# A change to a kernel

A Trainium2 kernel in raw Bass. Each change is traced through the code before it is run; then its result is given, and at the end why.

## The inputs

From the reference program:

~~~python
kernel_name = 'mk_adaln_d1_jaxref_r8_1d4467'
~~~

The reference program's inputs, by name, type and shape:

~~~text
L0_attn_x: float32 [4, 512, 128]
L0_attn_Wq: float32 [128, 128]
L0_attn_bq: float32 [128]
L0_attn_Wk: float32 [128, 128]
L0_attn_bk: float32 [128]
L0_attn_Wv: float32 [128, 128]
L0_attn_bv: float32 [128]
L0_attn_Wmix: float32 [128, 128]
L0_attn_bmix: float32 [128]
L0_ffn_in_proj_w: float32 [4, 384, 128]
L0_ffn_in_proj_b: float32 [4, 384]
L0_ffn_out_proj_w: float32 [4, 128, 128]
L0_ffn_out_proj_b: float32 [4, 128]
L0_ffn_ln1_w: float32 [4, 128]
L0_ffn_ln1_b: float32 [4, 128]
L0_ffn_lin1_w: float32 [4, 512, 128]
L0_ffn_lin1_b: float32 [4, 512]
L0_ffn_lin2_w: float32 [4, 128, 512]
L0_ffn_lin2_b: float32 [4, 128]
L0_ffn_ln2_w: float32 [4, 128]
L0_ffn_ln2_b: float32 [4, 128]
L0_ffn_gate_w: float32 [4, 128]
L0_ffn_gate_b: float32 [4]
L0_c: float32 [4, 128]
L0_wmod: float32 [128, 768]
~~~

## The kernel

This version passes the check below. Parts that the changes do not touch are left out, as marked.

~~~python
from contextlib import ExitStack
import concourse.bass as bass
from concourse import mybir
F32 = mybir.dt.float32
BF16 = mybir.dt.bfloat16
I32 = mybir.dt.int32
ALU = mybir.AluOpType
ACT = mybir.ActivationFunctionType
AX = mybir.AxisListType
P = 128
NB, S, D = 4, 512, 128
HD = 8
T = S // P
NE, TOPK, FF = 4, 2, 512
FC = FF // P
NQ = 4
NJ = 4
PARTS = 3
KROWS = PARTS * PARTS * HD
KALL = KROWS + PARTS
VW = 16
TICKS = NQ * T
PBUF = 4
RING = 3
EPS = 1e-5
SCALE = HD ** -0.5
MASKED = -1e30
NA = NB
NU = NA + NB * TOPK
W_IN, W_POST = 3 * D + 2, D + FF + FC * D + FC + 3
DMA = 16
def kind(u):
    return "A" if u < NA else "B"
ATTN_ITEMS = [
# ... lines 35 to 37 left out
PREP_ITEMS = {
    "A": [
        (0, 1, "loadA"), (0, 2, "ln1a"), (1, 0, "ln1b"), (1, 0, "nm1"), (1, 2, "hT-"), (1, 2, "hT"),
        (3, 0, "q-"), (3, 0, "q"), (3, 2, "q2"), (3, 2, "scrq"), (4, 0, "k-"), (4, 0, "k"), (4, 2, "k2"),
        (5, 0, "v-"), (5, 0, "v"), (6, 0, "scrk"),
    ],
    "B": [
        (0, 1, "loadB"), (2, 0, "q-"), (2, 0, "q"), (2, 2, "q2"), (2, 2, "scrq"), (2, 3, "k-"),
        (2, 3, "k"), (3, 1, "k2"), (3, 1, "scrk"), (4, 0, "v-"), (4, 0, "v"),
# ... lines 47 to 52 left out
POST_ITEMS = {
# ... lines 54 to 67 left out
TENSOR_ORDER = (("T0",), ("T1", "S0", "S1", "T2", "P"), ("S2",), ("T3", "S3"))
PIECES = {"out": 4}
PV_SLOT = 1
MISC = ("off0", "off1", "off2", "off3", "hT", "q", "k", "v", "O0", "O1", "aT", "opA", "opB", "h2T",
        "gate", "x1T", "ff0", "ff1", "ff2", "ff3", "out")
class Body:
    def __init__(self, first, count, misc_base):
        self.first, self.count, self.misc_base = first, count, misc_base
        u = first
        self.steps = kind(u) if 0 <= u < NU else None
# ... lines 78 to 87 left out
        self.misc = [n for _, _, n in self.items if n in MISC]
        users = [n for _, _, n in self.items if n.rstrip("-") in MISC]
        assert all(users[i + 1] == n[:-1] for i, n in enumerate(users) if n[-1] == "-"), users
    def at(self, u):
        self.u = u
        self.misc_now = self.misc_base + (u - self.first) * len(self.misc)
        return self
    def misc_use(self, name):
        return self.misc_now + self.misc.index(name)
def bodies():
    out, base = [], 0
    for first, count in ((-1, 1), (0, 1), (1, 1), (2, 1), (3, 1), (4, 1), (5, 1), (6, NU - 7), (NU - 1, 1), (NU, 1)):
        out.append(Body(first, count, base))
        base += count * len(out[-1].misc)
    return out
def walk(eng, slot_step, item, pv_step):
    def emit(b):
        for tick in range(TICKS):
            for slot in range(NJ):
                slot_step(b, tick, slot)
                if slot == PV_SLOT:
                    pv_step(b, tick)
                for t, c, name in b.items:
                    if (t, c) == (tick, slot):
                        item(b, name)
# ... lines 113 to 118 left out
def adaln_kernel(nc, x, w_attn, cols_attn, row_attn, w_exp, rows_exp, gate_wT, gate_b, cT, wmod, out):
    ctx = ExitStack()
    with ctx:
        def sb(name, shape, dt=F32):
            return ctx.enter_context(nc.sbuf_tensor(name, shape, dt))
        def pb(name, shape, dt=F32):
            return ctx.enter_context(nc.psum_tensor(name, shape, dt))
        def sem(name):
            return ctx.enter_context(nc.semaphore(name))
        kstk = sb("kstk", [P, NQ * NJ, S], BF16)
        qstk = sb("qstk", [P, NQ * NJ, S], BF16)
# ... lines 130 to 135 left out
        q_f = sb("q_f", [P, S])
        k_f = sb("k_f", [P, S])
        q_r = sb("q_r", [P, S])
        k_r = sb("k_r", [P, S])
        q_parts = sb("q_parts", [P, PARTS, S], BF16)
        k_parts = sb("k_parts", [P, PARTS, S], BF16)
        row_max = sb("row_max", [P, 2, T, NJ])
        max_r = sb("max_r", [P, 2, T, NJ])
        max_parts = sb("max_parts", [P, 2, T, PARTS, NJ], BF16)
        off_rows = sb("off_rows", [PARTS * NJ, 2, S], BF16)
# ... lines 146 to 189 left out
        before = sb("before", [P, NE, NE])
# ... lines 191 to 214 left out
        zeros = sb("zeros", [P, P])
        ones_row = sb("ones_row", [P, D])
        id_f = sb("id_f", [P, P])
        id_b = sb("id_b", [P, P], BF16)
        mask_q = sb("mask_q", [P, P], BF16)
        mask_k = sb("mask_k", [P, P], BF16)
        neg = sb("neg", [P, P], BF16)
        st_ps = pb("st_ps", [P, RING, S])
        s_ps = pb("s_ps", [P, RING, S])
        pv_ps = pb("pv_ps", [P, S])
        misc = pb("misc", [P, S])
        misc_b = misc[:, :].bitcast(BF16)
        misc_t = misc[:, :].rearrange("p (t d) -> p t d", t=T)
        stk_shape = [NQ * NJ, PARTS, PARTS, HD, S]
        q_dram = nc.dram_tensor("q_scratch", stk_shape, BF16).ap()
        k_dram = nc.dram_tensor("k_scratch", stk_shape, BF16).ap()
        mod_dram = nc.dram_tensor("mod_scratch", [NB, 6 * D], F32).ap()
        h2_dram = nc.dram_tensor("h2_scratch", [NB, S, D], F32).ap()
        h2T_dram = nc.dram_tensor("h2T_scratch", [NB, P, S], F32).ap()
        def hidden_bank(b, c):
            if b.steps:
                return misc[:, :]
            return st_ps[:, c, :] if c < RING else s_ps[:, c - RING, :]
        def tokens(a):
            return a.rearrange("(t p) d -> p t d", p=P)
        q_rows = q_dram.rearrange("(gp j sub) a i d n -> gp sub (a i d) j n", gp=2, j=NJ)
        k_rows = k_dram.rearrange("(gp j sub) a i d n -> gp sub (a i d) j n", gp=2, j=NJ)
        consts_in = sem("consts_in")
        cmod_in = sem("cmod_in")
        consts_made = sem("consts_made")
        ones_made = sem("ones_made")
        setup_chain = sem("setup_chain")
        setup_pool = sem("setup_pool")
# ... lines 248 to 256 left out
        max_done = sem("max_done")
        parts_ready = sem("parts_ready")
        parts_chain = sem("parts_chain")
        off_in = [sem(f"off{g}_in") for g in range(NQ)]
# ... lines 261 to 263 left out
        misc_free = sem("misc_free")
# ... lines 265 to 272 left out
        rest_ready = {n: sem(f"{n}_rest_ready") for n in "qk"}
        part_ready = {n: sem(f"{n}_part_ready") for n in "qk"}
        split = {n: sem(f"{n}_split") for n in "qk"}
        scr_out = sem("scr_out")
        stk_in = [sem(f"stk{g}_in") for g in range(NQ)]
# ... lines 278 to 296 left out
        a_out = sem("a_out")
# ... lines 298 to 300 left out
        LOADS = {"pa": 1, "pb": 2, "qa": 2, "qb": 4, "a_out": 3, "const": 5, "scr": 2 * PARTS * PARTS}
        block = ctx.enter_context(nc.Block())
        def wait(eng, s, value, bare=False):
            if isinstance(value, int):
                if value > 0:
                    eng.wait_ge(s, value)
                return
            if bare or eng.engine == nc.sync.engine:
                value = eng.to_reg(value)
                true_since_setup, n = {nc.sync.engine: (mod_out, DMA), nc.gpsimd.engine: (consts_made, 1),
                                       nc.vector.engine: (silu_exp, 1)}[eng.engine]
                eng.wait_ge(true_since_setup, n)
            eng.wait_ge(s, value)
        def over_tiles(row):
            return row.unsqueeze(1).to_broadcast([P, T, D])
        class Chain:
            def __init__(self, eng, s, per, unit):
                self.eng, self.s, self.per, self.base, self.n = eng, s, per, unit * per, 0
            def link(self, ins, bare_next=False):
                self.n += 1
                ins.then_inc(self.s, 1)
                wait(self.eng, self.s, self.base + self.n, bare_next)
            def end(self):
                assert self.n == self.per, (self.n, self.per)
        @block.sync
        def _(sp):
# ... lines 327 to 334 left out
            def store_modulation():
                sp.wait_ge(mod_made, 1)
                sp.dma_start(mod_dram, mod4[:, :, :].rearrange("b m d -> b (m d)")).then_inc(mod_out, DMA)
            def slot_step(b, tick, slot):
                pass
            def pv_step(b, tick):
                pass
            def load_stack(v, g):
                wait(sp, st_full, (v - 1) * NJ * TICKS + NJ * T * (g + 1))
                wait(sp, s_full, (v - 1) * NJ * TICKS + NJ * T * (g + 1))
                for dst, src in ((qstk, q_rows), (kstk, k_rows)):
                    sp.dma_start(dst[0:KROWS, NJ * g:NJ * g + NJ, :], src[g // 2, g % 2]).then_inc(stk_in[g], DMA)
            def load_off(b, v, g, name):
                wait(sp, misc_free, b.misc_use(name) + 1)
                sp.dma_start(qstk[KROWS:KALL, NJ * g:NJ * g + NJ, :], off_rows[:, g % 2, :]).then_inc(off_in[g], DMA)
            def part_made(b, name, i):
                if i == 0:
                    wait(sp, misc_free, b.misc_use(name) + 1)
                else:
                    wait(sp, (part_ready if i == 1 else split)[name], b.u + 2)
            def item(b, name):
# ... lines 356 to 371 left out
                elif name == "loadB":
                    w = u + 1 - NA
                    wait(sp, sel_ready, w // TOPK + 1)
                    wait(sp, a_out, (w // TOPK + 1) * LOADS["a_out"] * DMA)
                    e = sp.value_load(nsel[0:1, bass.ds(w, 1)], min_val=0, max_val=NE - 1)
                    wait(sp, vpad_ready, (w + NA) * NQ - 1)
                    sp.dma_start(h_T[:, :], h2T_dram[w // TOPK]).then_inc(pb_in, DMA)
                    sp.dma_start(w_in[:, :], w_exp[e, :, 0:W_IN]).then_inc(pb_in, DMA)
                elif name == "scrq":
                    v = u + 1
                    for g in range(NQ):
                        wait(sp, stk_in[g], v * 2 * DMA)
                    for i in range(PARTS):
                        part_made(b, "q", i)
                        for a in range(PARTS):
                            sp.dma_start(q_dram[:, a, i], q_parts[:, i, :]).then_inc(scr_out, DMA)
                    if b.first < 0:
                        store_modulation()
                elif name == "scrk":
                    v = u + 1
                    for a in range(PARTS):
                        part_made(b, "k", a)
                        for i in range(PARTS):
                            sp.dma_start(k_dram[:, a, i], k_parts[:, a, :]).then_inc(scr_out, DMA)
                    wait(sp, scr_out, (v + 1) * LOADS["scr"] * DMA)
                elif name == "loadPA":
                    v = u - 1
# ... lines 399 to 420 left out
                elif name == "h2T":
# ... lines 422 to 426 left out
                    wait(sp, h2_ready, v + 1)
                    sp.dma_start(tokens(h2_dram[v]), h2[:, :, :]).then_inc(a_out, DMA)
                elif name == "nm4":
                    w = u - 1 - NA
# ... lines 431 to 435 left out
        def _(pool):
            chain = Chain(pool, setup_pool, 7, 0)
# ... lines 438 to 440 left out
            chain.link(nc.gpsimd.affine_select(out=id_f[:, :], in_=id_f[:, :], compare_op=ALU.not_equal, fill=1.0,
                                               base=0, pattern=[[-1, P]], channel_multiplier=1))
            chain.link(nc.gpsimd.tensor_copy(id_b[:, :], id_f[:, :]))
            chain.link(nc.gpsimd.affine_select(out=neg[:, :], in_=zeros[:, :], compare_op=ALU.is_ge, fill=MASKED,
                                               base=0, pattern=[[-1, P]], channel_multiplier=1))
            chain.link(nc.gpsimd.tensor_copy(mask_q[:, :], neg[:, :]))
            chain.link(nc.gpsimd.affine_select(out=mask_k[:, :], in_=zeros[:, :], compare_op=ALU.is_ge, fill=MASKED,
                                               base=0, pattern=[[1, P]], channel_multiplier=-1))
            chain.end()
            nc.gpsimd.memset(minus_half[:, :], -0.5).then_inc(consts_made, 1)
            pool.wait_ge(consts_made, 1)
            def slot_step(b, tick, slot):
                pass
            def pv_step(b, tick):
                pass
            pool_tt = nc.gpsimd.tensor_tensor
            def power(i, unit):
                pool.wait_ge(var_ready[i], unit + 1)
                nc.gpsimd.tensor_tensor(rstd0[:, i, :], var_e[:, i, :], minus_half[:, :], ALU.pow)\
                  .then_inc(pow_ready[i], 1)
            def place_v(v, g):
                gp, sub = g // 2, g % 2
                wait(pool, pv_done, (v - 1) * TICKS + T * (g + 1), bare=True)
                nc.gpsimd.tensor_copy(
                    vpad[:, :, g, :, sub * VW:sub * VW + HD],
                    v_sb[:, :, :].rearrange("p k (gp j sub d) -> p k gp j sub d", gp=2, j=NJ, sub=2)[:, :, gp, :, sub, :],
                ).then_inc(vpad_ready, 1)
            def item(b, name):
# ... lines 469 to 477 left out
                elif name in ("q", "k"):
                    full, rest, parts = (q_f, q_r, q_parts) if name == "q" else (k_f, k_r, k_parts)
                    wait(pool, misc_free, b.misc_use(name) + 1)
                    pool_tt(rest[:, :], full[:, :], parts[:, 0, :], ALU.subtract).then_inc(rest_ready[name], 1)
                elif name in ("q2", "k2"):
                    rest, parts = (q_r, q_parts) if name == "q2" else (k_r, k_parts)
                    wait(pool, part_ready[name[0]], u + 2)
                    pool_tt(parts[:, 2, :], rest[:, :], parts[:, 1, :], ALU.subtract).then_inc(split[name[0]], 1)
                elif name == "preA":
                    pool.wait_ge(qa_in, u * LOADS["qa"] * DMA)
                    c = Chain(pool, pre_chain, 1, u - 1)
                    c.link(pool_tt(row_t[:, :], row_a[:, :], mod_post[:, 0, :], ALU.mult))
                    pool_tt(x_pre[:, :, :], x_post[:, :, :], over_tiles(row_t[:, :]), ALU.add).then_inc(pre_ready["A"], 1)
                elif name == "nm2":
                    n = u - 1
                    wait(pool, a_out, n * LOADS["a_out"] * DMA)
                    c = Chain(pool, h2_chain, 2, n)
                    c.link(pool_tt(row_w[:, :], mod_post[:, 2, :], ones_row[:, :], ALU.add))
# ... lines 496 to 531 left out
        def _(act):
            act.wait_ge(cmod_in, 2 * DMA)
            nc.scalar.activation(c_e[:, :], c_T[:, :], ACT.Exp, scale=-1.0).then_inc(silu_exp, 1)
            def slot_step(b, tick, slot):
                if not b.steps:
                    return
                n = b.u * NJ * TICKS + NJ * tick + slot
                key = tick % T
                lo = key * P if b.steps == "A" else 0
                act.wait_ge(st_full, n + 1)
                if slot == 0:
                    wait(act, pv_done, b.u * TICKS + tick - (PBUF - 1))
                nc.scalar.activation(probs[:, tick % PBUF, slot, lo:S], st_ps[:, (NJ * tick + slot) % RING, lo:S],
                                     ACT.Exp, scale=SCALE).then_inc(exp_done, 1)
            def pv_step(b, tick):
                gp = {8: 0, 0: 1}.get(tick)
                if gp is None or (gp == 0 and not b.steps) or (gp == 1 and not b.post):
                    return
                unit = b.u if gp == 0 else b.u - 1
                act.wait_ge(pv_done, unit * TICKS + 8 * (gp + 1))
                nc.scalar.activation(att_u[:, gp, :], pv_ps[:, :], ACT.Copy).then_inc(ev_done, 1)
            def normalise(i, unit, dst, src):
                act.wait_ge(rstd_ready[i], unit + 1)
                for t in range(T):
                    ins = nc.scalar.activation(dst[:, t, :], src[:, t, :], ACT.Identity, bias=shift[:, i, t:t + 1],
                                               scale=rstd[:, i, t:t + 1])
                ins.then_inc(norm_ready[i], 1)
            def copy_off(b, v, g, name):
                act.wait_ge(misc_full, b.misc_use(name) + 1)
                wait(act, off_in[(g - 2) % NQ], (v + (g >= 2)) * DMA)
                nc.scalar.activation(off_rows[:, g % 2, :], misc_b[0:PARTS * NJ, 0:S], ACT.Copy).then_inc(misc_free, 1)
            def item(b, name):
# ... lines 564 to 579 left out
                elif name == "hT":
                    act.wait_ge(misc_full, b.misc_use(name) + 1)
                    ca, sa = mod_cols[:, 1, bass.ds(u + 1, 1)], mod_cols[:, 0, bass.ds(u + 1, 1)]
                    nc.scalar.activation(h_T[:, :], misc[:, :], ACT.Identity, bias=sa, scale=ca).then_inc(misc_free, 1)
                elif name in ("q", "k"):
                    act.wait_ge(misc_full, b.misc_use(name) + 1)
                    col = 0 if name == "q" else 1
                    bias = cols_a[:, col:col + 1] if b.prep == "A" else w_in[:, 3 * D + col:3 * D + col + 1]
                    full, parts = (q_f, q_parts) if name == "q" else (k_f, k_parts)
                    nc.scalar.activation(full[:, :], misc[:, :], ACT.Identity, bias=bias)
                    wait(act, scr_out, (u + 1) * LOADS["scr"] * DMA)
                    nc.scalar.activation(parts[:, 0, :], misc[:, :], ACT.Identity, bias=bias).then_inc(misc_free, 1)
                elif name in ("q2", "k2"):
                    rest, parts = (q_r, q_parts) if name == "q2" else (k_r, k_parts)
                    act.wait_ge(rest_ready[name[0]], u + 2)
                    nc.scalar.activation(parts[:, 1, :], rest[:, :], ACT.Copy).then_inc(part_ready[name[0]], 1)
                elif name == "v":
                    act.wait_ge(misc_full, b.misc_use(name) + 1)
                    wait(act, vpad_ready, (u + 1) * NQ)
                    nc.scalar.activation(v_sb[:, :, :], misc_t, ACT.Copy).then_inc(misc_free, 1)
                elif name == "aT":
                    act.wait_ge(misc_full, b.misc_use(name) + 1)
                    if b.post == "B":
                        act.wait_ge(wp_in, (u - NA) * DMA)
                    bias = cols_a[:, 2:3] if b.post == "A" else w_post[:, W_POST - 3:W_POST - 2]
                    nc.scalar.activation(attn_T[:, :], misc[:, :], ACT.Identity, bias=bias).then_inc(misc_free, 1)
# ... lines 606 to 626 left out
        def _(pe):
            pe.wait_ge(silu_made, 1)
            for m in range(6):
                ins = nc.tensor.matmul(misc[:, m * NB:(m + 1) * NB], w_mod[:, m * D:(m + 1) * D], c_s[:, :],
                                       start=True, stop=True)
            ins.then_inc(mod_mm, 1)
            for i in range(2):
                w = 3 * D
                nc.tensor.matmul(s_ps[0:NB, i, 0:w], c_s[:, :], w_mod[:, i * w:(i + 1) * w], start=True, stop=True)\
                  .then_inc(mod_mm, 1)
            pe.wait_ge(consts_made, 1)
            pe.wait_ge(consts_in, LOADS["const"] * DMA)
            pe.wait_ge(cols_made, 1)
            def score_tile(b, tick, c):
                knd, v = (b.steps, b.u) if tick < 8 else (b.prep, b.u + 1)
                if not knd:
                    return
                g = 2 + tick // T if tick < 8 else (tick - 8) // T
                t = tick % T
                n = b.u * NJ * TICKS + NJ * 8 + NJ * tick + c
                if t == 0 and c == 0:
                    if b.first < 0 and g == 0:
                        pe.wait_ge(mod_made, 1)
                        pe.wait_ge(ones_made, 1)
                    pe.wait_ge(stk_in[g], (v + 1) * 2 * DMA)
                i = NJ * tick + c
                wait(pe, max_done, n - (RING - 1 if i else 0))
                bank = s_ps[:, i % RING, :]
                h = NJ * g + c
                keys = (t + 1) * P if knd == "A" else S
                ins = nc.tensor.matmul(bank[:, 0:keys], qstk[0:KROWS, h, t * P:(t + 1) * P], kstk[0:KROWS, h, 0:keys],
                                       start=True, stop=(knd == "B"))
                if knd == "A":
                    ins = nc.tensor.matmul(bank[:, t * P:keys], id_b[:, :], mask_q[:, :], start=False, stop=True)
                ins.then_inc(s_full, 1)
            def key_scores(b, tick, j):
                if b.steps:
                    g, key = tick // T, tick % T
                    if key == 0 and j == 0:
                        pe.wait_ge(off_in[g], (b.u + 1) * DMA)
                    i = NJ * tick + j
                    wait(pe, exp_done, b.u * NJ * TICKS + i - (RING - 1 if i else 0))
                    lo = key * P if b.steps == "A" else 0
                    h = NJ * g + j
                    ins = nc.tensor.matmul(st_ps[:, i % RING, lo:S], kstk[0:KALL, h, key * P:(key + 1) * P],
                                           qstk[0:KALL, h, lo:S], start=True, stop=(b.steps == "B"))
                    if b.steps == "A":
                        ins = nc.tensor.matmul(st_ps[:, i % RING, lo:lo + P], id_b[:, :], mask_k[:, :], start=False, stop=True)
                    ins.then_inc(st_full, 1)
            def slot_step(b, tick, slot):
                for op in TENSOR_ORDER[slot]:
                    if op == "P":
                        attention_product(b, tick)
                    else:
                        {"T": key_scores, "S": score_tile}[op[0]](b, tick, int(op[1]))
            def pv_step(b, tick):
                pass
            def attention_product(b, tick):
# ... lines 685 to 694 left out
                for j in range(NJ):
                    ins = nc.tensor.matmul(pv_ps[32 * j:32 * j + 32, lo:S], vpad[:, key, g, j, :],
                                           probs[:, s % PBUF, j, lo:S], start=(key == 0 and g % 2 == 0),
                                           stop=(key == T - 1 and g % 2 == 1), tile_position=(0, 32 * j))
                ins.then_inc(pv_done, 1)
            def turn_off(b, v, g, name):
                pe.wait_ge(parts_ready, v * NQ + g + 1)
                wait(pe, misc_free, b.misc_use(name))
                for t in range(T):
                    ins = nc.tensor.transpose(misc_b[0:PARTS * NJ, t * P:(t + 1) * P],
                                              max_parts[:, g % 2, t, :, :].rearrange("p i j -> p (i j)"), id_b[:, :])
                ins.then_inc(misc_full, 1)
            def in_misc(b, name, columns, piece, bank=misc[:, :], free=None):
                what = name.rstrip("-")
                pieces, left = PIECES.get(what, 2), len(name) - len(what)
                if left == pieces - 1:
                    wait(pe, misc_free, b.misc_use(free) + 1 if free else b.misc_use(what))
                n = S // columns // pieces
                for t in range((pieces - 1 - left) * n, (pieces - left) * n):
                    ins = piece(t, bank[:, t * columns:(t + 1) * columns])
                if left == 0:
                    ins.then_inc(misc_full, 1)
            def turn(src):
                return lambda t, dst: nc.tensor.transpose(dst, src[:, t, :], id_f[:, :])
            def turn_att(i):
                def piece(t, dst):
                    tile, gp = 2 * i + t // 2, t % 2
                    return nc.tensor.transpose(dst, att_u[:, gp, tile * P:(tile + 1) * P], id_f[:, :])
                return piece
            def to_features(w, src):
                def piece(t, dst):
                    return nc.tensor.matmul(dst, w, src[:, t * S // 2:(t + 1) * S // 2], start=True, stop=True)
                return piece
            def to_tokens(src, w):
                return lambda t, dst: nc.tensor.matmul(dst, src[:, t * P:(t + 1) * P], w, start=True, stop=True)
            def second_product(t, dst):
                for c in range(FC):
                    i = D + FF + c * D
                    ins = nc.tensor.matmul(dst, hid[:, c, t * P:(t + 1) * P], w_post[:, i:i + D],
                                           start=(c == 0), stop=(c == FC - 1))
                return ins
            def item(b, name):
                u = b.u
                w_qkv = w_a if b.prep == "A" else w_in
                what, first = name.rstrip("-"), name[-1] == "-"
                if what == "off0":
                    turn_off(b, u + 1, 0, name)
                elif what in ("off1", "off2", "off3"):
                    turn_off(b, u, int(name[3]), name)
                elif what == "hT":
                    if first:
                        pe.wait_ge(norm_ready[0], u + 2)
                    in_misc(b, name, P, turn(x_n))
                elif what in ("q", "k"):
                    if b.prep == "B" and name == "q-":
                        pe.wait_ge(pb_in, (u + 2 - NA) * LOADS["pb"] * DMA)
                    i = 0 if what == "q" else D
                    in_misc(b, name, S // 2, to_features(w_qkv[:, i:i + D], h_T))
                elif what == "v":
                    in_misc(b, name, P, to_tokens(h_T, w_qkv[:, 2 * D:3 * D]))
                elif what in ("O0", "O1"):
                    if first:
                        pe.wait_ge(ev_done, 2 * u)
                    in_misc(b, name, P, turn_att(int(what[1])))
                elif what == "aT":
                    in_misc(b, name, P, turn(attn))
                elif what == "opA":
                    in_misc(b, name, P, to_tokens(attn_T, w_a[:, 3 * D:4 * D]))
                elif what == "opB":
                    if first:
                        pe.wait_ge(wp_in, (u - NA) * DMA)
                    in_misc(b, name, P, to_tokens(attn_T, w_post[:, 0:D]))
                elif what == "h2T":
                    if first:
                        pe.wait_ge(norm_ready[1], u)
                    in_misc(b, name, P, turn(h2_n))
                elif what == "gate":
                    pe.wait_ge(hsum_ready, u)
                    wait(pe, misc_free, b.misc_use(name))
                    nc.tensor.matmul(misc[:, 0:NE], h_sum_b[:, :], gw[:, :], start=True, stop=True).then_inc(misc_full, 1)
                elif what == "x1T":
                    if first:
                        pe.wait_ge(norm_ready[2], u - NA)
                    in_misc(b, name, P, turn(x1_n))
                elif what in ("ff0", "ff1", "ff2", "ff3"):
                    i = D + int(what[2]) * P
                    in_misc(b, name, S // 2, to_features(w_post[:, i:i + P], x1_T), hidden_bank(b, int(what[2])),
                            None if b.steps else "x1T")
                elif what == "out":
                    in_misc(b, name, P, second_product)
            walk(pe, slot_step, item, pv_step)
        @block.vector
        def _(dve):
            v = nc.vector
            chain = Chain(dve, setup_chain, 22, 0)
            dve.wait_ge(silu_exp, 1)
            chain.link(v.tensor_scalar(c_e[:, :], c_e[:, :], 1.0, None, ALU.add))
            chain.link(v.reciprocal(c_s[:, :], c_e[:, :]))
            v.tensor_tensor(c_s[:, :], c_s[:, :], c_T[:, :], ALU.mult).then_inc(silu_made, 1)
            dve.wait_ge(mod_mm, 1)
            chain.link(v.tensor_copy(mod_cols[:, :, :].rearrange("p m b -> p (m b)"), misc[:, 0:6 * NB]))
            v.tensor_scalar(mod_cols[:, 1:5:3, :], mod_cols[:, 1:5:3, :], 1.0, None, ALU.add).then_inc(cols_made, 1)
            def setup_rest():
                dve.wait_ge(mod_mm, 3)
# ... lines 799 to 806 left out
                chain.link(v.tensor_scalar(mod_s[:, :, :], mod_s[:, :, :], -1.0, None, ALU.add))
                v.tensor_tensor(g_mod, mod_s[:, :, :], mod_a[:, :, :], ALU.mult).then_inc(mod_made, 1)
                chain.link(v.memset(kstk[64:96, :, :], 1.0))
                chain.link(v.memset(vpad[:, :, :, :, :], 0.0))
# ... lines 811 to 820 left out
            def ln_stats(chain, i, src):
                for t in range(T):
                    ins = v.bn_stats(stats[:, i, t, :], src[:, t, :])
                chain.link(ins, bare_next=True)
                for t in range(T):
                    ins = v.bn_aggr(mv[:, i, t, :], stats[:, i, t, :])
                chain.link(ins)
                v.tensor_scalar(var_e[:, i, :], mv[:, i, :, 1], EPS, None, ALU.add).then_inc(var_ready[i], 1)
            def ln_end(chain, i, unit):
                dve.wait_ge(pow_ready[i], unit + 1)
                a, c = newton[:, i, 0, :], newton[:, i, 1, :]
                chain.link(v.tensor_tensor(a, rstd0[:, i, :], rstd0[:, i, :], ALU.mult))
                chain.link(v.tensor_tensor(c, a, var_e[:, i, :], ALU.mult))
                chain.link(v.tensor_scalar(a, c, -0.5, 1.5, ALU.mult, ALU.add))
                chain.link(v.tensor_tensor(rstd[:, i, :], a, rstd0[:, i, :], ALU.mult))
                chain.end()
                v.scalar_tensor_tensor(out=shift[:, i, :], in0=mv[:, i, :, 0], scalar=-1.0, in1=rstd[:, i, :],
                                       op0=ALU.mult, op1=ALU.mult).then_inc(rstd_ready[i], 1)
            def slot_step(b, tick, c):
                knd, unit = (b.steps, b.u) if tick < 8 else (b.prep, b.u + 1)
                if not knd:
                    return
                g = 2 + tick // T if tick < 8 else (tick - 8) // T
                t = tick % T
                keys = (t + 1) * P if knd == "A" else S
                n = b.u * NJ * TICKS + NJ * 8 + NJ * tick + c
                dve.wait_ge(s_full, n + 1)
                v.tensor_reduce(row_max[:, g % 2, t, c:c + 1], s_ps[:, (NJ * tick + c) % RING, 0:keys], AX.X, ALU.max)\
                 .then_inc(max_done, 1)
            def split_max(unit, g, n):
                q = g % 2
                dve.wait_ge(max_done, n)
                chain = Chain(dve, parts_chain, 3, unit * NQ + g)
                chain.link(v.tensor_scalar(max_parts[:, q, :, 0, :], row_max[:, q, :, :], -1.0, None, ALU.mult))
                chain.link(v.scalar_tensor_tensor(out=max_r[:, q, :, :], in0=row_max[:, q, :, :], scalar=-1.0,
                                                  in1=max_parts[:, q, :, 0, :], op0=ALU.mult, op1=ALU.subtract))
                chain.link(v.tensor_copy(max_parts[:, q, :, 1, :], max_r[:, q, :, :]))
                chain.end()
                v.tensor_tensor(max_parts[:, q, :, 2, :], max_r[:, q, :, :], max_parts[:, q, :, 1, :], ALU.subtract)\
                 .then_inc(parts_ready, 1)
            def pv_step(b, tick):
                pass
# ... lines 863 to 953 left out
def kernel(**inputs):
# ... lines 955 to 959 left out
    at = {k[len("L0_attn_"):]: v for k, v in a.items() if k.startswith("L0_attn_")}
# ... lines 961 to 983 left out
    args = [nc.dram_tensor(k, v.shape, _mybir.dt.from_np(v.dtype), kind="ExternalInput").ap() for k, v in arrays.items()]
    args.append(nc.dram_tensor("out_x", arrays["in_x"].shape, _mybir.dt.float32, kind="ExternalOutput").ap())
# ... lines 986 to 989 left out
~~~

## The check

Each version is built for the chip and then run in the instruction-level simulator with its race detector on. The run must end, and the outputs must be finite and agree with the reference within bounds. A version can fail by a data race, a semaphore race, a deadlock, NaN or inf, wrong values, a read of memory that it has not written, or a refusal by the build. The simulator fills memory that was never written with NaN and refuses most reads of bytes that still belong to an earlier tile.

## Change 1, to the kernel above

~~~diff
--- before.py
+++ after.py
@@ -2,6 +2,7 @@
 import concourse.bass as bass
 from concourse import mybir
 F32 = mybir.dt.float32
+F32R = mybir.dt.float32r
 BF16 = mybir.dt.bfloat16
 I32 = mybir.dt.int32
 ALU = mybir.AluOpType
@@ -15,9 +16,12 @@
 FC = FF // P
 NQ = 4
 NJ = 4
-PARTS = 3
-KROWS = PARTS * PARTS * HD
+PARTS = 2
+HALF = 64
+PROD = PARTS * PARTS * HD
+KROWS = PROD + 1
 KALL = KROWS + PARTS
+SLOTS = NQ * NJ // 2
 VW = 16
 TICKS = NQ * T
 PBUF = 4
@@ -38,12 +42,12 @@
 PREP_ITEMS = {
     "A": [
         (0, 1, "loadA"), (0, 2, "ln1a"), (1, 0, "ln1b"), (1, 0, "nm1"), (1, 2, "hT-"), (1, 2, "hT"),
-        (3, 0, "q-"), (3, 0, "q"), (3, 2, "q2"), (3, 2, "scrq"), (4, 0, "k-"), (4, 0, "k"), (4, 2, "k2"),
+        (3, 0, "q-"), (3, 0, "q"), (3, 2, "scrq"), (4, 0, "k-"), (4, 0, "k"),
         (5, 0, "v-"), (5, 0, "v"), (6, 0, "scrk"),
     ],
     "B": [
-        (0, 1, "loadB"), (2, 0, "q-"), (2, 0, "q"), (2, 2, "q2"), (2, 2, "scrq"), (2, 3, "k-"),
-        (2, 3, "k"), (3, 1, "k2"), (3, 1, "scrk"), (4, 0, "v-"), (4, 0, "v"),
+        (0, 1, "loadB"), (2, 0, "q-"), (2, 0, "q"), (2, 2, "scrq"), (2, 3, "k-"),
+        (2, 3, "k"), (3, 1, "scrk"), (4, 0, "v-"), (4, 0, "v"),
     ],
     "all": [
         (6, 0, "stk0"), (8, 2, "vp0"), (9, 2, "stk1"), (10, 1, "vp1"), (12, 2, "mx0"), (12, 2, "stk2"),
@@ -65,7 +69,8 @@
         (12, 1, "ln4"), (12, 3, "nm4"),
     ],
 }
-TENSOR_ORDER = (("T0",), ("T1", "S0", "S1", "T2", "P"), ("S2",), ("T3", "S3"))
+TENSOR_ORDER = (("T0", "S0"), ("T1", "S1", "P"), ("T2", "S2"), ("T3", "S3"))
+PAIRED = (1, 0, 3, 2)
 PIECES = {"out": 4}
 PV_SLOT = 1
 MISC = ("off0", "off1", "off2", "off3", "hT", "q", "k", "v", "O0", "O1", "aT", "opA", "opB", "h2T",
@@ -125,8 +130,8 @@
             return ctx.enter_context(nc.psum_tensor(name, shape, dt))
         def sem(name):
             return ctx.enter_context(nc.semaphore(name))
-        kstk = sb("kstk", [P, NQ * NJ, S], BF16)
-        qstk = sb("qstk", [P, NQ * NJ, S], BF16)
+        kstk = sb("kstk", [P, SLOTS, S], F32R)
+        qstk = sb("qstk", [P, SLOTS, S], F32R)
         probs = sb("probs", [P, PBUF, NJ, S])
         vpad = sb("vpad", [P, T, NQ, NJ, 2 * VW])
         v_sb = sb("v_sb", [P, T, D])
@@ -135,14 +140,13 @@
         h_T = sb("h_T", [P, S])
         q_f = sb("q_f", [P, S])
         k_f = sb("k_f", [P, S])
-        q_r = sb("q_r", [P, S])
-        k_r = sb("k_r", [P, S])
-        q_parts = sb("q_parts", [P, PARTS, S], BF16)
-        k_parts = sb("k_parts", [P, PARTS, S], BF16)
-        row_max = sb("row_max", [P, 2, T, NJ])
-        max_r = sb("max_r", [P, 2, T, NJ])
-        max_parts = sb("max_parts", [P, 2, T, PARTS, NJ], BF16)
-        off_rows = sb("off_rows", [PARTS * NJ, 2, S], BF16)
+        q_hi = sb("q_hi", [P, S], F32R)
+        k_hi = sb("k_hi", [P, S], F32R)
+        q_lo = sb("q_lo", [P, S])
+        k_lo = sb("k_lo", [P, S])
+        row_max = sb("row_max", [P, 2, T, 2, NJ // 2])
+        max_parts = sb("max_parts", [P, 2, T, 2, PARTS, NJ // 2])
+        off_rows = sb("off_rows", [PARTS * NJ, 2, S])
         w_a = sb("w_a", [P, 4 * D])
         cols_a = sb("cols_a", [P, 3])
         row_a = sb("row_a", [P, D])
@@ -216,18 +220,17 @@
         ones_row = sb("ones_row", [P, D])
         id_f = sb("id_f", [P, P])
         id_b = sb("id_b", [P, P], BF16)
-        mask_q = sb("mask_q", [P, P], BF16)
-        mask_k = sb("mask_k", [P, P], BF16)
-        neg = sb("neg", [P, P], BF16)
+        id_2 = sb("id_2", [P, 2, P], BF16)
+        mask_q = sb("mask_q", [P, 2, P], BF16)
+        mask_k = sb("mask_k", [P, 2, P], BF16)
         st_ps = pb("st_ps", [P, RING, S])
         s_ps = pb("s_ps", [P, RING, S])
         pv_ps = pb("pv_ps", [P, S])
         misc = pb("misc", [P, S])
-        misc_b = misc[:, :].bitcast(BF16)
         misc_t = misc[:, :].rearrange("p (t d) -> p t d", t=T)
         stk_shape = [NQ * NJ, PARTS, PARTS, HD, S]
-        q_dram = nc.dram_tensor("q_scratch", stk_shape, BF16).ap()
-        k_dram = nc.dram_tensor("k_scratch", stk_shape, BF16).ap()
+        q_dram = nc.dram_tensor("q_scratch", stk_shape, F32).ap()
+        k_dram = nc.dram_tensor("k_scratch", stk_shape, F32).ap()
         mod_dram = nc.dram_tensor("mod_scratch", [NB, 6 * D], F32).ap()
         h2_dram = nc.dram_tensor("h2_scratch", [NB, S, D], F32).ap()
         h2T_dram = nc.dram_tensor("h2T_scratch", [NB, P, S], F32).ap()
@@ -237,8 +240,9 @@
             return st_ps[:, c, :] if c < RING else s_ps[:, c - RING, :]
         def tokens(a):
             return a.rearrange("(t p) d -> p t d", p=P)
-        q_rows = q_dram.rearrange("(gp j sub) a i d n -> gp sub (a i d) j n", gp=2, j=NJ)
-        k_rows = k_dram.rearrange("(gp j sub) a i d n -> gp sub (a i d) j n", gp=2, j=NJ)
+        heads = "(gp jj half sub) a i d n -> gp sub half (a i d) jj n"
+        q_rows = q_dram.rearrange(heads, gp=2, jj=2, half=2, sub=2)
+        k_rows = k_dram.rearrange(heads, gp=2, jj=2, half=2, sub=2)
         consts_in = sem("consts_in")
         cmod_in = sem("cmod_in")
         consts_made = sem("consts_made")
@@ -270,8 +274,6 @@
         pow_ready = [sem(f"pow{i}_ready") for i in range(4)]
         rstd_ready = [sem(f"rstd{i}_ready") for i in range(4)]
         norm_ready = [sem(f"norm{i}_ready") for i in range(4)]
-        rest_ready = {n: sem(f"{n}_rest_ready") for n in "qk"}
-        part_ready = {n: sem(f"{n}_part_ready") for n in "qk"}
         split = {n: sem(f"{n}_split") for n in "qk"}
         scr_out = sem("scr_out")
         stk_in = [sem(f"stk{g}_in") for g in range(NQ)]
@@ -298,7 +300,7 @@
         x1_ready = sem("x1_ready")
         acc_ready = sem("acc_ready")
         b_out = sem("b_out")
-        LOADS = {"pa": 1, "pb": 2, "qa": 2, "qb": 4, "a_out": 3, "const": 5, "scr": 2 * PARTS * PARTS}
+        LOADS = {"pa": 1, "pb": 2, "qa": 2, "qb": 4, "a_out": 3, "const": 5, "scr": 2 * PARTS * PARTS, "stk": 4, "off": 2}
         block = ctx.enter_context(nc.Block())
         def wait(eng, s, value, bare=False):
             if isinstance(value, int):
@@ -343,15 +345,16 @@
                 wait(sp, st_full, (v - 1) * NJ * TICKS + NJ * T * (g + 1))
                 wait(sp, s_full, (v - 1) * NJ * TICKS + NJ * T * (g + 1))
                 for dst, src in ((qstk, q_rows), (kstk, k_rows)):
-                    sp.dma_start(dst[0:KROWS, NJ * g:NJ * g + NJ, :], src[g // 2, g % 2]).then_inc(stk_in[g], DMA)
+                    for half in range(2):
+                        row = HALF * half
+                        sp.dma_start(dst[row:row + PROD, 2 * g:2 * g + 2, :].bitcast(F32), src[g // 2, g % 2, half])\
+                          .then_inc(stk_in[g], DMA)
             def load_off(b, v, g, name):
                 wait(sp, misc_free, b.misc_use(name) + 1)
-                sp.dma_start(qstk[KROWS:KALL, NJ * g:NJ * g + NJ, :], off_rows[:, g % 2, :]).then_inc(off_in[g], DMA)
-            def part_made(b, name, i):
-                if i == 0:
-                    wait(sp, misc_free, b.misc_use(name) + 1)
-                else:
-                    wait(sp, (part_ready if i == 1 else split)[name], b.u + 2)
+                for half in range(2):
+                    row = HALF * half
+                    sp.dma_start(qstk[row + KROWS:row + KALL, 2 * g:2 * g + 2, :].bitcast(F32),
+                                 off_rows[4 * half:4 * half + 4, g % 2, :]).then_inc(off_in[g], DMA)
             def item(b, name):
                 u = b.u
                 if name == "stk3":
@@ -380,19 +383,23 @@
                 elif name == "scrq":
                     v = u + 1
                     for g in range(NQ):
-                        wait(sp, stk_in[g], v * 2 * DMA)
+                        wait(sp, stk_in[g], v * LOADS["stk"] * DMA)
+                    wait(sp, misc_free, b.misc_use("q") + 1)
                     for i in range(PARTS):
-                        part_made(b, "q", i)
-                        for a in range(PARTS):
-                            sp.dma_start(q_dram[:, a, i], q_parts[:, i, :]).then_inc(scr_out, DMA)
+                        sp.dma_start(q_dram[:, 0, i], q_hi[:, :].bitcast(F32)).then_inc(scr_out, DMA)
+                    wait(sp, split["q"], v + 1)
+                    for i in range(PARTS):
+                        sp.dma_start(q_dram[:, 1, i], q_lo[:, :]).then_inc(scr_out, DMA)
                     if b.first < 0:
                         store_modulation()
                 elif name == "scrk":
                     v = u + 1
+                    wait(sp, misc_free, b.misc_use("k") + 1)
                     for a in range(PARTS):
-                        part_made(b, "k", a)
-                        for i in range(PARTS):
-                            sp.dma_start(k_dram[:, a, i], k_parts[:, a, :]).then_inc(scr_out, DMA)
+                        sp.dma_start(k_dram[:, a, 0], k_hi[:, :].bitcast(F32)).then_inc(scr_out, DMA)
+                    wait(sp, split["k"], v + 1)
+                    for a in range(PARTS):
+                        sp.dma_start(k_dram[:, a, 1], k_lo[:, :]).then_inc(scr_out, DMA)
                     wait(sp, scr_out, (v + 1) * LOADS["scr"] * DMA)
                 elif name == "loadPA":
                     v = u - 1
@@ -434,18 +441,27 @@
             sp.wait_ge(b_out, NB * TOPK * DMA)
         @block.gpsimd
         def _(pool):
-            chain = Chain(pool, setup_pool, 7, 0)
+            chain = Chain(pool, setup_pool, 18, 0)
             nc.gpsimd.memset(ones_row[:, :], 1.0)
             chain.link(nc.gpsimd.memset(id_f[:, :], 0.0))
             chain.link(nc.gpsimd.memset(zeros[:, :], 0.0))
-            chain.link(nc.gpsimd.affine_select(out=id_f[:, :], in_=id_f[:, :], compare_op=ALU.not_equal, fill=1.0,
-                                               base=0, pattern=[[-1, P]], channel_multiplier=1))
-            chain.link(nc.gpsimd.tensor_copy(id_b[:, :], id_f[:, :]))
-            chain.link(nc.gpsimd.affine_select(out=neg[:, :], in_=zeros[:, :], compare_op=ALU.is_ge, fill=MASKED,
-                                               base=0, pattern=[[-1, P]], channel_multiplier=1))
-            chain.link(nc.gpsimd.tensor_copy(mask_q[:, :], neg[:, :]))
-            chain.link(nc.gpsimd.affine_select(out=mask_k[:, :], in_=zeros[:, :], compare_op=ALU.is_ge, fill=MASKED,
-                                               base=0, pattern=[[1, P]], channel_multiplier=-1))
+            nc.gpsimd.affine_select(out=id_f[:, :], in_=id_f[:, :], compare_op=ALU.not_equal, fill=1.0,
+                                    base=0, pattern=[[-1, P]], channel_multiplier=1)
+            for c in range(2):
+                for rows, first in ((P, HALF * c - HALF), (HALF, HALF * c)):
+                    chain.link(nc.gpsimd.affine_select(
+                        out=id_2[0:rows, c, :], in_=zeros[0:rows, :], compare_op=ALU.not_equal, fill=1.0,
+                        base=first, pattern=[[-1, P]], channel_multiplier=1))
+                    chain.link(nc.gpsimd.affine_select(
+                        out=mask_q[0:rows, c, :], in_=zeros[0:rows, :], compare_op=ALU.is_ge, fill=MASKED,
+                        base=first, pattern=[[-1, P]], channel_multiplier=1))
+                    chain.link(nc.gpsimd.affine_select(
+                        out=mask_k[0:rows, c, :], in_=zeros[0:rows, :], compare_op=ALU.is_ge, fill=MASKED,
+                        base=-first, pattern=[[1, P]], channel_multiplier=-1))
+            for half in range(2):
+                row = HALF * half + PROD
+                chain.link(nc.gpsimd.memset(qstk[row:row + 1, :, :].bitcast(F32), 0.0))
+                chain.link(nc.gpsimd.memset(kstk[row:row + 1 + PARTS, :, :].bitcast(F32), 1.0))
             chain.end()
             nc.gpsimd.memset(minus_half[:, :], -0.5).then_inc(consts_made, 1)
             pool.wait_ge(consts_made, 1)
@@ -476,13 +492,9 @@
                 elif name == "st4":
                     power(3, u - 1 - NA)
                 elif name in ("q", "k"):
-                    full, rest, parts = (q_f, q_r, q_parts) if name == "q" else (k_f, k_r, k_parts)
+                    full, hi, lo = (q_f, q_hi, q_lo) if name == "q" else (k_f, k_hi, k_lo)
                     wait(pool, misc_free, b.misc_use(name) + 1)
-                    pool_tt(rest[:, :], full[:, :], parts[:, 0, :], ALU.subtract).then_inc(rest_ready[name], 1)
-                elif name in ("q2", "k2"):
-                    rest, parts = (q_r, q_parts) if name == "q2" else (k_r, k_parts)
-                    wait(pool, part_ready[name[0]], u + 2)
-                    pool_tt(parts[:, 2, :], rest[:, :], parts[:, 1, :], ALU.subtract).then_inc(split[name[0]], 1)
+                    pool_tt(lo[:, :], full[:, :], hi[:, :].bitcast(F32), ALU.subtract).then_inc(split[name], 1)
                 elif name == "preA":
                     pool.wait_ge(qa_in, u * LOADS["qa"] * DMA)
                     c = Chain(pool, pre_chain, 1, u - 1)
@@ -558,8 +570,8 @@
                 ins.then_inc(norm_ready[i], 1)
             def copy_off(b, v, g, name):
                 act.wait_ge(misc_full, b.misc_use(name) + 1)
-                wait(act, off_in[(g - 2) % NQ], (v + (g >= 2)) * DMA)
-                nc.scalar.activation(off_rows[:, g % 2, :], misc_b[0:PARTS * NJ, 0:S], ACT.Copy).then_inc(misc_free, 1)
+                wait(act, off_in[(g - 2) % NQ], (v + (g >= 2)) * LOADS["off"] * DMA)
+                nc.scalar.activation(off_rows[:, g % 2, :], misc[0:PARTS * NJ, :], ACT.Copy).then_inc(misc_free, 1)
             def item(b, name):
                 u = b.u
                 if name == "off0":
@@ -585,14 +597,10 @@
                     act.wait_ge(misc_full, b.misc_use(name) + 1)
                     col = 0 if name == "q" else 1
                     bias = cols_a[:, col:col + 1] if b.prep == "A" else w_in[:, 3 * D + col:3 * D + col + 1]
-                    full, parts = (q_f, q_parts) if name == "q" else (k_f, k_parts)
+                    full, hi = (q_f, q_hi) if name == "q" else (k_f, k_hi)
+                    wait(act, scr_out, (u + 1) * LOADS["scr"] * DMA)
                     nc.scalar.activation(full[:, :], misc[:, :], ACT.Identity, bias=bias)
-                    wait(act, scr_out, (u + 1) * LOADS["scr"] * DMA)
-                    nc.scalar.activation(parts[:, 0, :], misc[:, :], ACT.Identity, bias=bias).then_inc(misc_free, 1)
-                elif name in ("q2", "k2"):
-                    rest, parts = (q_r, q_parts) if name == "q2" else (k_r, k_parts)
-                    act.wait_ge(rest_ready[name[0]], u + 2)
-                    nc.scalar.activation(parts[:, 1, :], rest[:, :], ACT.Copy).then_inc(part_ready[name[0]], 1)
+                    nc.scalar.activation(hi[:, :], misc[:, :], ACT.Identity, bias=bias).then_inc(misc_free, 1)
                 elif name == "v":
                     act.wait_ge(misc_full, b.misc_use(name) + 1)
                     wait(act, vpad_ready, (u + 1) * NQ)
@@ -637,6 +645,11 @@
             pe.wait_ge(consts_made, 1)
             pe.wait_ge(consts_in, LOADS["const"] * DMA)
             pe.wait_ge(cols_made, 1)
+            def masked(bank, half, mask):
+                for c in range(2):
+                    rows = slice(HALF * half, HALF * half + HALF)
+                    ins = nc.tensor.matmul(bank, id_2[rows, c, :], mask[rows, c, :], start=False, stop=(c == 1))
+                return ins
             def score_tile(b, tick, c):
                 knd, v = (b.steps, b.u) if tick < 8 else (b.prep, b.u + 1)
                 if not knd:
@@ -648,30 +661,32 @@
                     if b.first < 0 and g == 0:
                         pe.wait_ge(mod_made, 1)
                         pe.wait_ge(ones_made, 1)
-                    pe.wait_ge(stk_in[g], (v + 1) * 2 * DMA)
+                    pe.wait_ge(stk_in[g], (v + 1) * LOADS["stk"] * DMA)
                 i = NJ * tick + c
                 wait(pe, max_done, n - (RING - 1 if i else 0))
                 bank = s_ps[:, i % RING, :]
-                h = NJ * g + c
+                half, h = PAIRED[c] % 2, 2 * g + PAIRED[c] // 2
+                rows = slice(HALF * half, HALF * half + KROWS)
                 keys = (t + 1) * P if knd == "A" else S
-                ins = nc.tensor.matmul(bank[:, 0:keys], qstk[0:KROWS, h, t * P:(t + 1) * P], kstk[0:KROWS, h, 0:keys],
+                ins = nc.tensor.matmul(bank[:, 0:keys], qstk[rows, h, t * P:(t + 1) * P], kstk[rows, h, 0:keys],
                                        start=True, stop=(knd == "B"))
                 if knd == "A":
-                    ins = nc.tensor.matmul(bank[:, t * P:keys], id_b[:, :], mask_q[:, :], start=False, stop=True)
+                    ins = masked(bank[:, t * P:keys], half, mask_q)
                 ins.then_inc(s_full, 1)
             def key_scores(b, tick, j):
                 if b.steps:
                     g, key = tick // T, tick % T
                     if key == 0 and j == 0:
-                        pe.wait_ge(off_in[g], (b.u + 1) * DMA)
+                        pe.wait_ge(off_in[g], (b.u + 1) * LOADS["off"] * DMA)
                     i = NJ * tick + j
                     wait(pe, exp_done, b.u * NJ * TICKS + i - (RING - 1 if i else 0))
                     lo = key * P if b.steps == "A" else 0
-                    h = NJ * g + j
-                    ins = nc.tensor.matmul(st_ps[:, i % RING, lo:S], kstk[0:KALL, h, key * P:(key + 1) * P],
-                                           qstk[0:KALL, h, lo:S], start=True, stop=(b.steps == "B"))
+                    half, h = j % 2, 2 * g + j // 2
+                    rows = slice(HALF * half, HALF * half + KALL)
+                    ins = nc.tensor.matmul(st_ps[:, i % RING, lo:S], kstk[rows, h, key * P:(key + 1) * P],
+                                           qstk[rows, h, lo:S], start=True, stop=(b.steps == "B"))
                     if b.steps == "A":
-                        ins = nc.tensor.matmul(st_ps[:, i % RING, lo:lo + P], id_b[:, :], mask_k[:, :], start=False, stop=True)
+                        ins = masked(st_ps[:, i % RING, lo:lo + P], half, mask_k)
                     ins.then_inc(st_full, 1)
             def slot_step(b, tick, slot):
                 for op in TENSOR_ORDER[slot]:
@@ -701,8 +716,8 @@
                 pe.wait_ge(parts_ready, v * NQ + g + 1)
                 wait(pe, misc_free, b.misc_use(name))
                 for t in range(T):
-                    ins = nc.tensor.transpose(misc_b[0:PARTS * NJ, t * P:(t + 1) * P],
-                                              max_parts[:, g % 2, t, :, :].rearrange("p i j -> p (i j)"), id_b[:, :])
+                    ins = nc.tensor.transpose(misc[0:PARTS * NJ, t * P:(t + 1) * P],
+                                              max_parts[:, g % 2, t].rearrange("p h i j -> p (h i j)"), id_f[:, :])
                 ins.then_inc(misc_full, 1)
             def in_misc(b, name, columns, piece, bank=misc[:, :], free=None):
                 what = name.rstrip("-")
@@ -786,7 +801,7 @@
         @block.vector
         def _(dve):
             v = nc.vector
-            chain = Chain(dve, setup_chain, 22, 0)
+            chain = Chain(dve, setup_chain, 21, 0)
             dve.wait_ge(silu_exp, 1)
             chain.link(v.tensor_scalar(c_e[:, :], c_e[:, :], 1.0, None, ALU.add))
             chain.link(v.reciprocal(c_s[:, :], c_e[:, :]))
@@ -806,7 +821,6 @@
                 chain.link(v.tensor_scalar(mod_s[:, :, :], g_mod, 0.0, 2.0, ALU.is_ge, ALU.mult))
                 chain.link(v.tensor_scalar(mod_s[:, :, :], mod_s[:, :, :], -1.0, None, ALU.add))
                 v.tensor_tensor(g_mod, mod_s[:, :, :], mod_a[:, :, :], ALU.mult).then_inc(mod_made, 1)
-                chain.link(v.memset(kstk[64:96, :, :], 1.0))
                 chain.link(v.memset(vpad[:, :, :, :, :], 0.0))
                 for g in range(NQ):
                     i = (g % 2) * VW + HD
@@ -845,18 +859,16 @@
                 keys = (t + 1) * P if knd == "A" else S
                 n = b.u * NJ * TICKS + NJ * 8 + NJ * tick + c
                 dve.wait_ge(s_full, n + 1)
-                v.tensor_reduce(row_max[:, g % 2, t, c:c + 1], s_ps[:, (NJ * tick + c) % RING, 0:keys], AX.X, ALU.max)\
-                 .then_inc(max_done, 1)
+                half, j = PAIRED[c] % 2, PAIRED[c] // 2
+                v.tensor_reduce(row_max[:, g % 2, t, half, j:j + 1], s_ps[:, (NJ * tick + c) % RING, 0:keys], AX.X, ALU.max,
+                                negate=True).then_inc(max_done, 1)
             def split_max(unit, g, n):
                 q = g % 2
                 dve.wait_ge(max_done, n)
-                chain = Chain(dve, parts_chain, 3, unit * NQ + g)
-                chain.link(v.tensor_scalar(max_parts[:, q, :, 0, :], row_max[:, q, :, :], -1.0, None, ALU.mult))
-                chain.link(v.scalar_tensor_tensor(out=max_r[:, q, :, :], in0=row_max[:, q, :, :], scalar=-1.0,
-                                                  in1=max_parts[:, q, :, 0, :], op0=ALU.mult, op1=ALU.subtract))
-                chain.link(v.tensor_copy(max_parts[:, q, :, 1, :], max_r[:, q, :, :]))
+                chain = Chain(dve, parts_chain, 1, unit * NQ + g)
+                chain.link(v.tensor_copy(max_parts[:, q, :, :, 0, :].bitcast(F32R), row_max[:, q]))
                 chain.end()
-                v.tensor_tensor(max_parts[:, q, :, 2, :], max_r[:, q, :, :], max_parts[:, q, :, 1, :], ALU.subtract)\
+                v.tensor_tensor(max_parts[:, q, :, :, 1, :], row_max[:, q], max_parts[:, q, :, :, 0, :], ALU.subtract)\
                  .then_inc(parts_ready, 1)
             def pv_step(b, tick):
                 pass
~~~

### Trace

1. Hunks in order.
   - Constants: PARTS 3 to 2, PROD=32, KROWS=33, KALL=35, HALF=64, SLOTS=8, F32R added.
   - PREP_ITEMS: "q2" and "k2" dropped.
   - TENSOR_ORDER reordered; PAIRED=(1,0,3,2) added.
   - SBUF: kstk/qstk [128,8,512] F32R; q_hi/k_hi, q_lo/k_lo, row_max, max_parts, off_rows reshaped; q_r, k_r, q_parts, k_parts, max_r, neg gone; id_2, mask_q, mask_k [P,2,P].
   - misc_b removed; DRAM scratch F32; head rearrange split by `half`.
   - Semaphores rest_ready and part_ready gone; LOADS gains stk 4 and off 2.
   - sync: load_stack, load_off, scrq, scrk.
   - gpsimd: setup chain 18, q/k residual.
   - scalar: copy_off, q/k.
   - tensor: masked, score_tile, key_scores, turn_off.
   - vector: setup chain 21, negated reduce, split_max chain 1.

2. Chain counts. Pool: two memsets link (2), the loop gives 2*2*3=12 (14), the halves give 2*2=4 (18). This equals `Chain(pool, setup_pool, 18, 0)`. Vector loses only the kstk memset link: 22-1=21. split_max has one link with per=1 and base unit*NQ+g, so the waits run 1, 2, 3 and so on. All counts agree.

3. Who fills each stack row that is read? In half 0, rows 0..31 come from the stack DMA, row 32 from the Pool memset (0 in qstk, 1 in kstk), and qstk rows 33..34 from load_off; kstk rows 32..34 come from `memset(kstk[row:row + 1 + PARTS...], 1.0)`. Half 1 has the same at 64..95, 96 and 97..98. score_tile reads 33 rows and key_scores 35. The memsets precede consts_made, which PE waits on. Rows 35..63 and 99..127 are never written, and no matmul slice reaches them. Memset starts are partitions 32 and 96.

4. Do the removed constants leave an unwritten read? `id_b` loses its writer. Its printed readers were the two mask matmuls and turn_off, now id_2 and id_f. Left-out lines of attention_product and others cannot be checked; no printed line reads it. `neg` was local to the setup.

5. Masks. For rows p<64 the second pass has first=64c, so id_2[p,c,x]=1 at x=p+64c. For p>=64 the first pass has first=64c-64, giving x=(p-64)+64c. In either half c=0,1 cover all 128 identity rows once. mask_q is kept where p+first-x>=0, so key<=query. mask_k is kept where x-p-first>=0, so query>=key. The 128-row pass then 64-row pass overlap on rows 0..63, but each affine_select is followed by a link wait. id_f's own select follows the linked memsets and comes before many linked instructions and consts_made on a FIFO engine; no Pool instruction reads its result here.

6. Head mapping. DRAM head=(gp jj half sub), and the old j equals 2*jj+half. load_stack puts it at row 64*half, slot 2g+jj. key_scores uses half=j%2, h=2g+j//2, so the head order for vpad is kept. score_tile takes head PAIRED[c]; the vector step writes row_max[half=PAIRED[c]%2, PAIRED[c]//2]. c=0 means head 1 on both engines; c=3 means head 2. The transpose orders partitions (h i j), 8 rows; load_off takes rows 4*half..4*half+3 as (i,j) into 2 partitions by 2 slots, 2048 elements each side. Consistent.

7. Products. q_dram[:,0,i]=hi and [:,1,i]=lo; k_dram[:,a,0]=hi and [:,a,1]=lo. The 32 rows hold hh, hl, lh, ll over 8 features. Offsets: the reduce carries negate=True, hi is the F32R copy, lo is the subtraction, and both meet kstk ones. The Trainium skill does not give float32r's mantissa width; a residual of a rounded part is short, so the sum should stay near fp32. DMA sides are bitcast to F32, so the SWDGE-only cast that the skill's DMA page ties to a float32r destination does not arise on sync.

8. Buffer reuse of q_f, hi and lo. Could ACT overwrite q_f while Pool reads it? ACT now waits `scr_out, (u+1)*8*16` before the full write. For u=-1 that is 0; for u=0 it is 128; for u=10 it is 1408. The last scratch DMAs of each tensor waited on split, which follows Pool's read. Sync ends scrk with `wait(sp, scr_out, (v + 1) * ...)`, so later DMAs cannot fill the count early. Pool's lo write waits on misc_free, after ACT's wait. The moved wait closes this race.

9. Stack semaphores. Four DMAs per group and unit match `(v + 1) * LOADS["stk"] * DMA`=64(v+1), and scrq waits 64v on every group before rewriting DRAM. off_in gets 2*16 per use; copy_off waits (v + (g >= 2))*32 before reusing off_rows[g%2]. Reload of qstk slots 2g,2g+1 waits st_full and s_full on the same group boundaries as the tiles read.

10. Does the new PE order deadlock? Per tick: T0,S0 | T1,S1,P | T2,S2 | T3,S3. ACT slot c consumes Tc and vector slot c consumes Sc, each now issued in its own slot. At tick t>0, S0 needs n-2 maxima, ending with S1 of tick t-1, issued earlier. At i=0 all n are required because i=63 also used bank 0; the vector step (15,3) precedes any new-body item. stk0 is queued at (6,0) for tick 8, stk1 at (9,2) for 12, stk2 at (12,2) for the next tick 0. stk3's position is left out. mod_made is required by S0 at tick 8; the vector slot step there already needs S0, so setup_rest has to come earlier. No cycle appears.

11. PSUM. The skill's PSUM page warns that two TensorE writes from different row tiles into one bank collide. T0 uses half 0 in an st_ps bank while S0 uses half 1 in an s_ps bank. Inside a bank, score and masked use the same half. Reuse by the other half comes three tiles later, after exp_done or max_done. For A the mask columns lie within the start=True output, whose bits are set. Closed by the ring waits.

12. max_parts and row_max. The last subtraction reads row_max with no wait behind it. mx0 at (12,2) reads parity 0, while ticks 12..15 write parity 1; parity 0 returns at the next body's tick 0, behind several s_full waits. The hi part is written before the subtraction reads it, by the chain wait. The transpose is fp32 in, fp32 identity, fp32 out, 8 partitions of misc.

13. Space. Stacks stay at 16384 bytes per partition each. Query/key buffers go from 10240 to 8192, off_rows from 2048 to 4096, and the small tensors add under 1 KiB. Growth is small.

14. No fault is found in printed lines. The residual risks are a builder rule on float32r operands fed by F32 writers, and an unseen id_b reader. The riskiest new access is ACT's earlier write of q_f, closed by `wait(act, scr_out, (u + 1) * LOADS["scr"] * DMA)` placed before it. The forecast is that the version passes.

Verdict before the run: it passes the check (chance of passing: 77 in 100).

### Result

The version passed the check. It also gave the right result on a Trainium2 chip.

## Why change 1 passed

A near version failed with a data race:

~~~text
RaceCondition: Serialization hazard (Pool instruction with Q7 core 0 writing SBUF partitions 32-47 then Pool instruction with Q7 core 2 writing SBUF partitions 32-47): the earlier instruction is Pool instruction #23 and engine Pool is only synchronized with Pool instructions through #21 when the current instruction issues; two Q7 cores both reading, or both writing, the same 16 SBUF partitions at the same time can corrupt data and hang the Pool engine (seen on trn2 hardware). Make the Pool engine wait for the earlier instruction's completion before it issues the current one.
Earlier instruction:
[cut]
~~~

From that version to this one:

~~~diff
--- before.py
+++ after.py
@@ -70,5 +70,5 @@
     ],
 }
-TENSOR_ORDER = (("T0", "S1"), ("T1", "S0", "P"), ("T2", "S3"), ("T3", "S2"))
+TENSOR_ORDER = (("T0", "S0"), ("T1", "S1", "P"), ("T2", "S2"), ("T3", "S3"))
 PAIRED = (1, 0, 3, 2)
 PIECES = {"out": 4}
@@ -442,5 +442,5 @@
         @block.gpsimd
         def _(pool):
-            chain = Chain(pool, setup_pool, 14, 0)
+            chain = Chain(pool, setup_pool, 18, 0)
             nc.gpsimd.memset(ones_row[:, :], 1.0)
             chain.link(nc.gpsimd.memset(id_f[:, :], 0.0))
@@ -459,9 +459,9 @@
                         out=mask_k[0:rows, c, :], in_=zeros[0:rows, :], compare_op=ALU.is_ge, fill=MASKED,
                         base=-first, pattern=[[1, P]], channel_multiplier=-1))
-            chain.end()
             for half in range(2):
                 row = HALF * half + PROD
-                nc.gpsimd.memset(qstk[row:row + 1, :, :].bitcast(F32), 0.0)
-                nc.gpsimd.memset(kstk[row:row + 1 + PARTS, :, :].bitcast(F32), 1.0)
+                chain.link(nc.gpsimd.memset(qstk[row:row + 1, :, :].bitcast(F32), 0.0))
+                chain.link(nc.gpsimd.memset(kstk[row:row + 1 + PARTS, :, :].bitcast(F32), 1.0))
+            chain.end()
             nc.gpsimd.memset(minus_half[:, :], -0.5).then_inc(consts_made, 1)
             pool.wait_ge(consts_made, 1)
~~~

The place most easily broken is the new Pool setup in `for half in range(2)`. Its memsets start at partitions 32 and 96. By the message's rule, cores are counted from the operand's start partition, so core 0 writes partitions 32-47 in the memsets at `row` 32. An instruction that starts at partition 0 reaches the same partitions with core 2. Pool's cores do not wait for each other between instructions (the Trainium skill, GPSIMD engine page).

The near version issued all four memsets without a link, after `chain.end()`, and then `nc.gpsimd.memset(minus_half[:, :], -0.5)`. Its message names exactly "core 0 writing SBUF partitions 32-47 then ... core 2". The pair is likely a `row` 32 memset and the `minus_half` memset, whose shape is not printed. The hazard is real on trn2.

Here each memset is wrapped in `chain.link(...)`, which increments `setup_pool` and waits for that count before Pool issues the next instruction. The last link before the loop likewise orders the start-0 selects before the first memset. The budget matches: 2 + 12 + 4 = 18 links. The unlinked `id_f` select is followed by a select that also starts at partition 0, so every core stays on its own partitions.

The trace in hindsight. The right outcome rested on the data-flow steps, chiefly 2, 3 and 6 to 9. Step 2 counted the 18 links and step 3 noted "Memset starts are partitions 32 and 96", but neither asked which Q7 core serves them, so the real danger was never closed. Step 14 instead called the `q_f` write riskiest.

Step 11 is false in "three tiles later": at a body boundary `i`=63 and `i`=0 both use bank 0, one tile apart; step 10's wait for all n covers it.

Steps 4 and 10 leaned on left-out lines (`id_b` readers, stk3, `setup_rest`), and step 14 on unknown float32r rules. The pass settles the build and value doubts for this version, and the chip run gave the right result.

To carry over. When Pool instructions with a non-zero start partition are added, count the Q7 cores from each operand's start and check that a completion wait separates them from neighbours that reach the same 16 partitions with another core.
